# A change to a kernel

A Trainium2 kernel in raw Bass. Each change is traced through the code before it is run; then its result is given, and at the end why.

## The inputs

The reference program's inputs, by name, type and shape:

~~~text
x: float32 [8, 224, 512]
ctx_1024: float32 [8, 750, 512]
mask_BxSxS2_bf0: bool [8, 224, 750]
L0_attn_Wq: float32 [512, 512]
L0_attn_bq: float32 [512]
L0_attn_Wk: float32 [512, 512]
L0_attn_bk: float32 [512]
L0_attn_Wv: float32 [512, 512]
L0_attn_bv: float32 [512]
L0_attn_Wo: float32 [512, 512]
L0_attn_bo: float32 [512]
L0_attn_prior_lambda: float32 []
L0_xattn_Wq: float32 [512, 512]
L0_xattn_Wk: float32 [512, 512]
L0_xattn_Wv: float32 [512, 512]
L0_xattn_Wout: float32 [512, 512]
L0_xattn_b_out: float32 [512]
L0_ffn_We: float32 [8, 512, 512]
L0_ffn_be: float32 [8, 512]
L0_ffn_Wg: float32 [8, 512]
L0_ffn_bg: float32 [8]
~~~

## The kernel

This version passes the check below. Parts that the changes do not touch are left out, as marked.

~~~python
from contextlib import ExitStack
import concourse.bass as bass
from concourse import mybir
F32 = mybir.dt.float32
F32R = mybir.dt.float32r
I32 = mybir.dt.int32
U32 = mybir.dt.uint32
U8 = mybir.dt.uint8
ALU = mybir.AluOpType
ACT = mybir.ActivationFunctionType
B, S, D = 8, 224, 512
H, HD = 16, 32
NE, TOP = 8, 8
P = 128
KC = D // P
HC = P // HD
T = 112
NT = S // T
STEPS = 2 * B
TOKENS = B * S
MT = TOKENS // P
EARLY = 8
GROUPS = ((0, EARLY), (EARLY, MT))
FOURS = ((0, 4), (4, 8), (8, 12), (12, 14))
LOADS = ((0, 8), (8, 10), (10, 12), (12, 14))
ROOT = float(HD) ** 0.5
SCALE = 1.0 / ROOT
EPS = 1e-5
MASKED = -1.0e30
LOWEST = -3.0e38
RSQRT_MAGIC = float(0x5F3759DF)
LT, LC, LV = 3, 4, 5
DRAIN = H + LV
P_RING, W_RING = 4, 4
TURN_SLOTS = {"self": {("x", 0): 0, ("x", 1): 1},
              "cross": {("c", 0): 0, ("c", 1): 1, ("x", 0): 1, ("x", 1): 2}}
ATT_SLOT = (3, 6)
STACK_DMAS = 12
LN_OPS = 15
SELF_SLOT = {"k": 1, "q": 0, "v": 2, "o": 3}
CROSS_SLOT = {"k": 4, "q": 0, "v": 5, "o": 1}
EXPERT_SLOT = (2, 3)
def weight_jobs():
    jobs = []
    for m, slot, eng in (("self_k", 1, "dve"), ("self_q", 0, "dve"), ("self_v", 2, "dve"), ("self_o", 3, "dve"),
                         ("cross_k", 4, "pool"), ("cross_v", 5, "pool"), ("cross_q", 0, "dve"),
                         ("cross_o", 1, "pool"), ("e0", 2, "pool"), ("e1", 3, "pool")):
        jobs += [(m, c, slot, eng) for c in range(KC)]
    return jobs
JOBS = weight_jobs()
JOBS_AT = {}
for _c in range(8):
    JOBS_AT[(0, 2 + _c)] = [16 + _c]
for _c in range(4):
    JOBS_AT.setdefault((B - 1, _c // 2), []).append(24 + _c)
    JOBS_AT[(B - 1, 8 + _c)] = [28 + _c]
for _c in range(8):
    JOBS_AT[(STEPS - 2, 2 * _c)] = [32 + _c]
def fill_pieces(nxt, with_output):
    pieces = []
    if nxt:
        for what in ("c", "x") if nxt == "cross" else ("x",):
            pieces += [(what, f, 0, 4 * T) for f in range(2)]
    if with_output:
        pieces += [("o", h, m, D) for h in range(4) for m in range(6)]
    if nxt:
        pieces += [("p", f, m, S) for f in range(2) for m in range(24)]
        pieces += [("v", t, m, D) for t in range(NT) for m in range(12)]
        pieces += [("p", f, m, S) for f in range(2, 4) for m in range(24)]
    return pieces
def fill_slots(nxt, with_output):
    pieces = fill_pieces(nxt, with_output)
    slots, end, done = [[] for _ in range(H)], {}, 0
    total = sum(p[3] for p in pieces if (p[0], p[1]) not in TURN_SLOTS[nxt])
    first = max(TURN_SLOTS[nxt].values()) + 1
    for what, f, m, cost in pieces:
        if (what, f) in TURN_SLOTS[nxt]:
            n = TURN_SLOTS[nxt][(what, f)]
        else:
            n = first + done * (H - first) // total
            done += cost
        slots[n].append((what, f, m))
        end[(what, f)] = n
    return slots, end
def last_fill_slots():
    slots, end = [[] for _ in range(H)], {}
    for what, first in (("o", 0), ("O", 9)):
        for h in range(4):
            for m in range(6):
                slots[first + h].append((what, h, m))
            end[(what, h)] = first + h
    for t in range(EARLY):
        end[("t", t)] = 5 + t // 2
    for g in range(2):
        end[("l", g)] = 14 + g
    for (what, f), n in end.items():
        if what in ("t", "l"):
            slots[n].append((what, f, 0))
    return slots, end
def schedule(nxt, with_output):
    slots, end = fill_slots(nxt, with_output) if nxt else last_fill_slots()
    assert not nxt or end[("p", 3)] == H - 1
    return slots, end
def lo_count(job, eng):
    return sum(JOBS[m][3] == eng for m in range(job + 1))
def decoder_layer(nc, a, out):
    with ExitStack() as ctx:
        def sb(name, shape, dt=F32, stack=ctx):
            return stack.enter_context(nc.sbuf_tensor(name, shape, dt))
        def sem(name):
            return ctx.enter_context(nc.semaphore(name))
        x1_dram = nc.dram_tensor("x1_rows", (B, S, D), F32).ap()
        x2_dram = nc.dram_tensor("x2_rows", (B, S, D), F32).ap()
        w_raw = sb("w_raw", [P, W_RING, D])
        weights = {s: sb(f"weights{s}", [P, 2, KC, D], F32R) for s in EXPERT_SLOT}
        ident = sb("ident", [P, P])
        qkv_bias = sb("qkv_bias", [P, 3, KC])
        late_bias = sb("late_bias", [T, NT, S])
        lam = sb("lam", [T, 1])
        mask_u8 = sb("mask_u8", [T, NT, S], U8)
        mask_bias = sb("mask_bias", [T, NT, S])
        out_bias = sb("out_bias", [T, 2, D])
        residual = sb("residual", [T, NT, D])
        rows = sb("rows", [T, NT, D])
        stats = sb("stats", [T, NT, 6])
        mean_var = sb("mean_var", [T, NT, 2])
        var_eps = sb("var_eps", [T, NT])
        rstd = sb("rstd", [T, NT])
        newton = sb("newton", [T, NT])
        neg_mean_rstd = sb("neg_mean_rstd", [T, NT])
        neg_max = sb("neg_max", [T, P_RING, NT])
        row_sum = sb("row_sum", [T, P_RING, NT])
        recip = sb("recip", [T, P_RING, NT])
        gate_raw = sb("gate_raw", [P, KC, NE])
        gate_w = sb("gate_w", [P, 2, KC, NE], F32R)
        gate_bias = sb("gate_bias", [P, NE])
        iota = sb("iota", [P, NE])
        attn = ExitStack()
        for s in (4, 5, 0):
            weights[s] = sb(f"weights{s}", [P, 2, KC, D], F32R, attn)
        src_x = sb("src_x", [P, 2, KC, S], F32R, attn)
        src_c = sb("src_c", [P, 2, KC, S], F32R, attn)
        nat_x = sb("nat_x", [T, NT, D], F32, attn)
        nat_c = sb("nat_c", [T, NT, D], F32, attn)
        qk = sb("qk", [P, 4, 2 * S], F32R, attn)
        values_next = sb("values_next", [T, NT, D], F32, attn)
        values = sb("values", [T, NT, D], F32, attn)
        probs = sb("probs", [T, P_RING, NT, S], F32, attn)
        probs_t = sb("probs_t", [T, 2, NT * S], F32, attn)
        stacks = [sb(f"stack{w}", [3 * HD, HC, 2, 2 * S], F32R, attn) for w in range(2)]
        attended = sb("attended", [P, 2, KC, S], F32R, attn)
        weights[1] = sb("weights1", [P, 2, KC, D], F32R, attn)
        attn.close()
        moe = ctx.enter_context(ExitStack())
        acc = sb("acc", [P, MT, D], F32, moe)
        logits_t = sb("logits_t", [NE, TOKENS], F32, moe)
        logits = sb("logits", [P, MT, NE], F32, moe)
        top = sb("top", [P, MT, TOP], F32, moe)
        top_at = sb("top_at", [P, MT, TOP], U32, moe)
        top_f = sb("top_f", [P, MT, 2], F32, moe)
        pair_w = sb("pair_w", [P, 4, MT], F32, moe)
        one_hot = sb("one_hot", [P, 2, MT, NE], F32, moe)
        gates = sb("gates", [P, MT, NE], F32, moe)
        gate_hl = sb("gate_hl", [P, MT, 3 * NE], F32R, moe)
        x2t = sb("x2t", [P, MT, 2, KC, P], F32R, moe)
        be_raw = sb("be_raw", [3 * NE, D], F32, moe)
        be_lo = sb("be_lo", [3 * NE, D], F32R, moe)
        be_stack = sb("be_stack", [3 * NE, D], F32R, moe)
        gates_t = sb("gates_t", [3 * NE, TOKENS], F32R, moe)
        m_stats = sb("m_stats", [P, MT, 6], F32, moe)
        m_mean_var = sb("m_mean_var", [P, MT, 2], F32, moe)
        m_var = sb("m_var", [P, MT], F32, moe)
        m_rstd = sb("m_rstd", [P, MT], F32, moe)
        m_newton = sb("m_newton", [P, MT], F32, moe)
        m_shift = sb("m_shift", [P, MT], F32, moe)
        def bank(name):
            return ctx.enter_context(nc.psum_tensor(name, [P, 512], F32))
# ... lines 178 to 214 left out
        def head(i, n):
            return i * H + n + 1
        def copies(i, n):
            if n < 0:
                i, n = i - 1, n + H
            if n % 4 == 3:
                return copied_act, i * (H // 4) + n // 4 + 1
            return copied_dve, i * (H - H // 4) + n - n // 4 + 1
        def wait_alone(eng, *waits):
            waits = [(semaphore, value if isinstance(value, int) else eng.snap(eng.to_reg(value)))
                     for semaphore, value in waits]
            eng.wait_ge(ident_in, 16)
            for semaphore, value in waits:
                eng.wait_ge(semaphore, value)
        def cross(kind):
            return kind == "cross"
        def key_tiles(kind, qt):
            return qt + 1 if cross(kind) else NT
        def turned_at(kind, qt, kt):
            if cross(kind) and kt == 1:
                return S
            return kt * S + qt * T
        def turned_cols(kind):
            return S + T if cross(kind) else NT * S
        def slots_of(kind):
            return CROSS_SLOT if cross(kind) else SELF_SLOT
        def sources(kind):
            return (src_x, src_c) if cross(kind) else (src_x, src_x)
        def projection_bias(kind, what, c):
            return qkv_bias[:, {"q": 0, "k": 1, "v": 2}[what], c:c + 1]
        FILLS = (("k", 0), ("q", 0), ("k", 1), ("q", 1))
        PLANE = {"q": 0, "k": 2}
        def three_passes(ps, stationary, moving):
            steps = [(sl, ml, c) for c in range(KC) for sl, ml in ((0, 0), (0, 1), (1, 0))]
            return [(ps, stationary(sl, c), moving(ml, c), n == 0, n == len(steps) - 1)
                    for n, (sl, ml, c) in enumerate(steps)]
        def run(matmuls):
            last = None
            for ps, lhs, rhs, first, end in matmuls:
                last = nc.tensor.matmul(ps, lhs, rhs, start=first, stop=end)
            return last
        def projection(kind, f):
            what, unit = FILLS[f]
            w = weights[slots_of(kind)[what]]
            src = sources(kind)[0 if what == "q" else 1]
            found = []
            for cc in range(2):
                o = P * (2 * unit + cc)
                found += three_passes(proj_bank[f % 2][:, cc * S:cc * S + S],
                                      lambda hl, c: w[:, hl, c, o:o + P], lambda hl, c: src[:, hl, c, :])
            return found
        def pe_turn_source(pe, s, kind, what, f):
            if what == "c":
                nat, done = nat_c, c_turned
                if f == 0:
                    pe.wait_ge(c_in, (s - B) * 16 + 16)
            else:
                nat, done = nat_x, x_turned
                if f == 0:
                    pe.wait_ge(x_in, s * 16 + 16)
            if what == "x" and cross(kind):
                pe.wait_ge(c_lo, (s - B) * 2 + f + 1)
            elif not (isinstance(s, int) and s == 0):
                pe.wait_ge(qk_lo, s * 4 - 1 + f)
            for cc in range(2):
                for t in range(NT):
                    last = nc.tensor.transpose(proj_bank[f % 2][:, cc * S + t * T:cc * S + t * T + T],
                                               nat[:, t, (2 * f + cc) * P:(2 * f + cc + 1) * P], ident[0:T, 0:T])
            last.then_inc(done, 1)
        def pe_projection_piece(pe, s, kind, f, at):
            if at == 0:
                if f < 2:
# ... lines 287 to 289 left out
                    pe_wait_weights(pe, kind, FILLS[f][0], s)
                    if not isinstance(s, int) or s >= 3:
                        pe.wait_ge(rows_added, (s - 3) * 2 + f + 1)
                else:
# ... lines 294 to 297 left out
        def pe_wait_weights(pe, kind, what, s):
            first = {("self", "k"): 0, ("self", "q"): 0, ("self", "v"): 0, ("self", "o"): 0,
                     ("cross", "k"): B, ("cross", "q"): B, ("cross", "v"): B, ("cross", "o"): B}[(kind, what)]
            if isinstance(s, int) and s == first:
                job = max(m for m, j in enumerate(JOBS) if j[0] == f"{kind}_{what}")
                pe.wait_ge(w_lo[JOBS[job][3]], lo_count(job, JOBS[job][3]))
        def value_fill(kind, t):
            w = weights[slots_of(kind)["v"]]
            src = sources(kind)[1]
            return three_passes(proj_bank[t][0:T, :], lambda hl, c: src[:, hl, c, t * T:t * T + T],
                                lambda hl, c: w[:, hl, c, :])
        def pe_value_piece(pe, s, kind, t, at):
            if at == 0:
                if t == 0:
                    pe_wait_weights(pe, kind, "v", s)
                pe.wait_ge(qk_lo, s * 4 + t + 1)
            last = run(value_fill(kind, t)[at:at + 1])
            if at == 11:
                last.then_inc(v_full, 1)
        def pe_scores(pe, i, kind, n):
            unit, slot = divmod(n, 8)
            c, j = divmod(slot, HC)
            st, o = stacks[unit], c * S
            if slot == 0:
                pe.wait_ge(stacked[unit], i * 16 * STACK_DMAS + 16 * STACK_DMAS)
            if not (isinstance(i, int) and i == 0 and n < 2):
                pe.wait_ge(biased, head(i, n - 2))
            for qt in range(NT):
                w = key_tiles(kind, qt) * T
                last = nc.tensor.matmul(score_bank[n % 2][0:T, qt * S:qt * S + w],
                                        st[:, j, 0, o + qt * T:o + qt * T + T], st[:, j, 1, o:o + w],
                                        start=True, stop=True)
            last.then_inc(scored, 1)
        def pe_turn_probs(pe, i, kind, n):
            pe.wait_ge(normed, head(i, n))
            if not (isinstance(i, int) and i == 0 and n < 2):
                pe.wait_ge(*copies(i, n - 2))
            for qt in range(NT):
                for kt in range(key_tiles(kind, qt)):
                    o = turned_at(kind, qt, kt)
                    last = nc.tensor.transpose(turn_bank[n % 2][0:T, o:o + T],
                                               probs[:, n % P_RING, qt, kt * T:kt * T + T], ident[0:T, 0:T])
            last.then_inc(turned, 1)
        def pe_values(pe, i, kind, n):
            unit, slot = divmod(n, 8)
            c, j = divmod(slot, HC)
            if slot == 0 and not (isinstance(i, int) and i == 0):
                pe.wait_ge(att_lo, i * 2 + unit - 1)
            if slot == 0:
                pe.wait_ge(v_placed[unit], i * 16 + 16)
            pe.wait_ge(*copies(i, n))
            for kt in range(NT):
                q0 = T if cross(kind) and kt == 1 else 0
                o = turned_at(kind, q0 // T, kt)
                last = nc.tensor.matmul(value_bank[unit][HD * j:HD * j + HD, c * S + q0:c * S + S],
                                        values[:, kt, n * HD:n * HD + HD], probs_t[:, n % 2, o:o + S - q0],
                                        start=kt == 0, stop=kt == NT - 1)
            last.then_inc(pv_done, 1)
        def pe_output_piece(pe, k, kind, h, m, banks_read):
# ... lines 357 to 365 left out
            w = weights[slots_of(kind)["o"]]
            fill = three_passes(proj_bank[t][0:T, :], lambda hl, c: attended[:, hl, c, t * T:t * T + T],
                                lambda hl, c: w[:, hl, c, :])
            last = run(fill[6 * half + m:6 * half + m + 1])
            if m == 5 and half == 1:
                last.then_inc(o_full, 1)
            elif m == 5 and t == 1:
                last.then_inc(att_half_read, 1)
        def pe_piece(pe, i, kinds, piece):
            before2, before, _, nxt = kinds
            what, f, m = piece
            if what in ("c", "x"):
                pe_turn_source(pe, i + 1, nxt, what, f)
            elif what == "p":
                pe_projection_piece(pe, i + 1, nxt, f, m)
            elif what == "v":
                pe_value_piece(pe, i + 1, nxt, f, m)
            elif what == "o":
                pe_output_piece(pe, i - 2, before2, f, m, (x_lo, i * 2 + 3) if nxt else (qk_lo, i * 4 + 3))
            elif what == "O":
                pe_output_piece(pe, i - 1, before, f, m, (m_lo, EARLY - 1))
            elif what == "t":
                pe_turn_tile(pe, f)
            elif what == "l":
                pe_logits(pe, f)
        def pe_step(pe, i, kinds):
            before2, before, kind, nxt = kinds
            pieces, _ = schedule(nxt, before2)
            for n in range(H if nxt else DRAIN):
                if n < H - 1:
                    pe_scores(pe, i, kind, n + 1)
                elif nxt:
                    pe_scores(pe, i + 1, nxt, 0)
                if n - LT < 0:
                    if before:
                        pe_turn_probs(pe, i - 1, before, n - LT + H)
                elif n - LT < H:
                    pe_turn_probs(pe, i, kind, n - LT)
                if n - LV >= 0:
                    pe_values(pe, i, kind, n - LV)
                elif before:
                    pe_values(pe, i - 1, before, n - LV + H)
                if n < H:
                    for piece in pieces[n]:
                        pe_piece(pe, i, kinds, piece)
                if n == H + 1:
                    pe_turn_logits(pe, 0)
        def act_split(act, dst_hi, ps, bias):
            if bias is None:
                return nc.scalar.activation(dst_hi, ps, ACT.Copy)
            return nc.scalar.activation(dst_hi, ps, ACT.Identity, bias=bias)
        def dve_split(dst_lo, ps, bias, src_hi):
            if bias is None:
                return nc.vector.tensor_tensor(dst_lo, ps, src_hi, ALU.subtract)
            return nc.vector.scalar_tensor_tensor(dst_lo, ps, bias, src_hi, ALU.add, ALU.subtract)
        def source_split(eng, s, kind, f, is_context, is_act):
            dst, hi_done, lo_done, full = ((src_c, c_hi, c_lo, c_turned) if is_context
                                           else (src_x, x_hi, x_lo, x_turned))
            j = s - B if is_context else s
            ps = proj_bank[f % 2][:, 0:2 * S].rearrange("p (c n) -> p c n", c=2)
            if is_act:
                eng.wait_ge(full, j * 2 + f + 1)
                act_split(eng, dst[:, 0, 2 * f:2 * f + 2, :], ps, None).then_inc(hi_done, 1)
            else:
                eng.wait_ge(hi_done, j * 2 + f + 1)
                dve_split(dst[:, 1, 2 * f:2 * f + 2, :], ps, None, dst[:, 0, 2 * f:2 * f + 2, :]).then_inc(lo_done, 1)
        def projection_split(eng, s, kind, f, is_act):
# ... lines 433 to 435 left out
            if is_act:
                eng.wait_ge(qk_full, s * 4 + f + 1)
                if not (isinstance(s, int) and s == 0 and unit == 0):
                    eng.wait_ge(stacked[1 - unit], s * 16 * STACK_DMAS + (16 * STACK_DMAS if unit else 0))
            else:
# ... lines 441 to 448 left out
            last.then_inc(qk_hi if is_act else qk_lo, 1)
        def attended_split(eng, i, kind, unit, is_act):
            ps = value_bank[unit][:, 0:2 * S].rearrange("p (c n) -> p c n", c=2)
            if is_act:
                eng.wait_ge(pv_done, head(i, 8 * unit + 7))
                if not (isinstance(i, int) and i == 0):
                    if unit == 0:
                        eng.wait_ge(att_half_read, i)
                    else:
                        eng.wait_ge(o_full, i * 2)
            else:
                eng.wait_ge(att_hi, i * 2 + unit + 1)
            parts = [(slice(0, 2), None)] if cross(kind) else [
                (slice(cc, cc + 1), projection_bias(kind, "v", 2 * unit + cc)) for cc in range(2)]
            for sl, bias in parts:
                at = slice(2 * unit + sl.start, 2 * unit + sl.stop)
                if is_act:
                    last = act_split(eng, attended[:, 0, at, :], ps[:, sl, :], bias)
                else:
                    last = dve_split(attended[:, 1, at, :], ps[:, sl, :], bias, attended[:, 0, at, :])
            last.then_inc(att_hi if is_act else att_lo, 1)
        def act_weight_hi(act, m):
            name, c, slot, _ = JOBS[m]
            act.wait_ge(raw_in[m % W_RING], 16 * (m // W_RING + 1))
            if c == 0:
                if name in ("cross_q", "cross_o"):
                    act.wait_ge(qk_full, 4 * B)
                if name == "e0":
                    act.wait_ge(v_full, 2 * B)
                if name == "e1":
                    act.wait_ge(o_full, 2 * B)
            nc.scalar.activation(weights[slot][:, 0, c, :], w_raw[:, m % W_RING, :], ACT.Copy).then_inc(w_hi, 1)
        def weight_lo(eng, m, which):
            _, c, slot, _ = JOBS[m]
            eng.wait_ge(w_hi, m + 1)
            e = nc.vector if which == "dve" else nc.gpsimd
            e.tensor_tensor(weights[slot][:, 1, c, :], w_raw[:, m % W_RING, :], weights[slot][:, 0, c, :],
                            ALU.subtract).then_inc(w_lo[which], 1)
        def act_exp(act, i, kind, n):
            r = n % P_RING
            act.wait_ge(biased, head(i, n))
            for qt in range(NT):
                w = key_tiles(kind, qt) * T
                last = nc.scalar.activation(probs[:, r, qt, 0:w], probs[:, r, qt, 0:w], ACT.Exp,
                                            bias=neg_max[:, r, qt:qt + 1], scale=-1.0,
                                            accum_out=row_sum[:, r, qt:qt + 1])
            last.then_inc(exp_done, 1)
        def copy_turned(eng, i, kind, n, is_act):
            eng.wait_ge(turned, head(i, n))
            if not (isinstance(i, int) and i == 0 and n < 2):
                eng.wait_ge(pv_done, head(i, n - 2))
            w = turned_cols(kind)
            if is_act:
                nc.scalar.activation(probs_t[:, n % 2, 0:w], turn_bank[n % 2][0:T, 0:w], ACT.Copy).then_inc(copied_act, 1)
            else:
                nc.vector.tensor_copy(probs_t[:, n % 2, 0:w], turn_bank[n % 2][0:T, 0:w]).then_inc(copied_dve, 1)
        def act_values(act, s, t):
            act.wait_ge(v_full, s * 2 + t + 1)
            if t == 0 and not (isinstance(s, int) and s == 0):
                for unit in range(2):
                    act.wait_ge(v_placed[unit], s * 16)
            nc.scalar.activation(values_next[:, t, :], proj_bank[t][0:T, :], ACT.Copy).then_inc(v_copied, 1)
        def fill_done(eng, i, nxt, what, f, is_act):
            if what in ("c", "x"):
                source_split(eng, i + 1, nxt, f, what == "c", is_act)
            elif what == "p":
                projection_split(eng, i + 1, nxt, f, is_act)
            elif what == "v" and is_act:
                act_values(eng, i + 1, f)
            elif what == "t":
                tile_split(eng, f, is_act)
            elif what == "l" and is_act:
                act_logits(eng, f)
        def act_norm_rows(act, i):
            act.wait_ge(ln_step, i * LN_OPS + LN_OPS)
            for t in range(NT):
                last = nc.scalar.activation(rows[:, t, :], rows[:, t, :], ACT.Identity,
                                            bias=neg_mean_rstd[:, t:t + 1], scale=rstd[:, t:t + 1])
            last.then_inc(rows_normed, 1)
        def act_step(act, i, kinds):
            before2, before, kind, nxt = kinds
            _, end = schedule(nxt, before2)
            for n in range(H if nxt else DRAIN):
                for m in JOBS_AT.get((i, n), []) if isinstance(i, int) else []:
                    act_weight_hi(act, m)
                if n < H:
                    act_exp(act, i, kind, n)
                m = n - LC
                if m % 4 == 3 and m < H:
                    if m >= 0:
                        copy_turned(act, i, kind, m, True)
                    elif before:
                        copy_turned(act, i - 1, before, m + H, True)
                for (what, f), slot in end.items():
                    if slot == n:
                        fill_done(act, i, nxt, what, f, True)
                if before and n == ATT_SLOT[0]:
                    attended_split(act, i - 1, before, 0, True)
                if before and n == ATT_SLOT[1]:
                    attended_split(act, i - 1, before, 1, True)
                if before2 and n == end[("o", 3)] + 8:
                    act_norm_rows(act, i - 2)
                if not nxt and n == H - 2:
                    attended_split(act, i, kind, 0, True)
                if not nxt and n == end[("O", 3)] + 7:
                    act_norm_rows(act, i - 1)
            if not nxt:
                attended_split(act, i, kind, 1, True)
        def dve_bias_max(dve, i, kind, n):
            r = n % P_RING
            if n == 0 and cross(kind):
                dve.wait_ge(bias_ready, i - B + 1)
            if n == 8 and cross(kind):
                dve.wait_ge(bias_doubled, (i - B) * 16 + 16)
            if not (isinstance(i, int) and i == 0 and n < P_RING):
                dve.wait_ge(turned, head(i, n - P_RING))
            wait_alone(dve, (scored, head(i, n)))
            bias = mask_bias if cross(kind) and n < 8 else late_bias
            for qt in range(NT):
                w = key_tiles(kind, qt) * T
                last = nc.vector.tensor_tensor_reduce(probs[:, r, qt, 0:w], score_bank[n % 2][0:T, qt * S:qt * S + w],
                                                      bias[:, qt, 0:w], -SCALE, -MASKED * SCALE * 1e-3, ALU.add, ALU.min,
                                                      neg_max[:, r, qt:qt + 1])
            last.then_inc(biased, 1)
        def dve_keep_sum(dve, i, n):
            r = n % P_RING
            dve.wait_ge(exp_done, head(i, n))
            nc.vector.tensor_scalar(row_sum[:, r, :], row_sum[:, r, :], 0.5, None, ALU.max).then_inc(sum_kept, 1)
        def dve_recip(dve, i, kind, n):
            r = n % P_RING
            if cross(kind):
                dve.wait_ge(sum_kept, head(i - B, n))
            else:
                dve.wait_ge(exp_done, head(i, n))
            nc.vector.reciprocal(recip[:, r, :], row_sum[:, r, :]).then_inc(recip_ready, 1)
        def dve_add_rows(dve, i, t):
            if t == 0:
                dve.wait_ge(residual_ready, i + 1)
                if not (isinstance(i, int) and i == 0):
                    dve.wait_ge(rows_stored, i * 16)
            dve.wait_ge(o_full, i * 2 + t + 1)
            nc.vector.tensor_tensor(rows[:, t, :], proj_bank[t][0:T, :], residual[:, t, :],
                                    ALU.add).then_inc(rows_added, 1)
        def rsqrt_ops(var, mean, r, tmp, shift):
            v = nc.vector
            ops = [lambda: v.tensor_scalar(r.bitcast(I32), var.bitcast(I32), 1, None, ALU.logical_shift_right),
                   lambda: v.tensor_scalar(r.bitcast(I32), r.bitcast(I32), -1.0, RSQRT_MAGIC, ALU.mult, ALU.add)]
            for _ in range(3):
                ops += [lambda: v.tensor_tensor(tmp, r, r, ALU.mult),
                        lambda: v.scalar_tensor_tensor(tmp, tmp, -0.5, var, ALU.mult, ALU.mult),
                        lambda: v.scalar_tensor_tensor(r, tmp, 1.5, r, ALU.add, ALU.mult)]
            return ops + [lambda: v.scalar_tensor_tensor(shift, mean, -1.0, r, ALU.mult, ALU.mult)]
        def dve_ln_op(dve, i, k):
            if k == 0:
                dve.wait_ge(rows_added, i * 2 + 2)
                nc.vector.bn_stats(stats[:, 0, :], rows[:, 0, :])
                last = nc.vector.bn_stats(stats[:, 1, :], rows[:, 1, :])
            elif k == 1:
                wait_alone(dve, (ln_step, i * LN_OPS + k))
                nc.vector.bn_aggr(mean_var[:, 0, :], stats[:, 0, :])
                last = nc.vector.bn_aggr(mean_var[:, 1, :], stats[:, 1, :])
            elif k == 2:
                dve.wait_ge(ln_step, i * LN_OPS + k)
                last = nc.vector.tensor_scalar(var_eps[:, :], mean_var[:, :, 1], EPS, None, ALU.add)
            else:
                dve.wait_ge(ln_step, i * LN_OPS + k)
                last = rsqrt_ops(var_eps[:, :], mean_var[:, :, 0], rstd[:, :], newton[:, :],
                                 neg_mean_rstd[:, :])[k - 3]()
            last.then_inc(ln_step, 1)
        def dve_step(dve, i, kinds):
            before2, before, kind, nxt = kinds
            _, end = schedule(nxt, before2)
            for n in range(H if nxt else DRAIN):
                if n < H:
                    dve_bias_max(dve, i, kind, n)
                if n == 0:
                    fill_done(dve, i - 1, kind, "p", 3, False)
                for (what, f), slot in end.items():
                    if slot == n - 1 and (what, f) != ("p", 3):
                        fill_done(dve, i, nxt, what, f, False)
                if before and n == ATT_SLOT[0] + 1:
                    attended_split(dve, i - 1, before, 0, False)
                if before and n == ATT_SLOT[1] + 1:
                    attended_split(dve, i - 1, before, 1, False)
                for m in JOBS_AT.get((i, n), []) if isinstance(i, int) else []:
                    if JOBS[m][3] == "dve":
                        weight_lo(dve, m, "dve")
                summed = (i, kind, n - 1) if n >= 1 else (i - 1, before, H - 1)
                if summed[1] and n <= H and cross(summed[1]):
                    dve_keep_sum(dve, summed[0], summed[2])
                m = n - LC
                if m % 4 != 3 and m < H:
                    if m >= 0:
                        copy_turned(dve, i, kind, m, False)
                    elif before:
                        copy_turned(dve, i - 1, before, m + H, False)
                if summed[1] and n <= H:
                    dve_recip(dve, *summed)
                for (what, f), slot in end.items():
                    if slot == n - 1 and what in ("o", "O") and f >= 2:
                        dve_add_rows(dve, i - 2 if what == "o" else i - 1, f - 2)
                for what, step in (("o", i - 2), ("O", i - 1)):
                    if (what, 3) in end and (what == "O" or before2) and 2 <= n - end[(what, 3)] <= 6:
                        at = n - end[(what, 3)] - 1
                        for k in range((at - 1) * 3, at * 3):
                            dve_ln_op(dve, step, k)
                if not nxt and n == H - 1:
                    attended_split(dve, i, kind, 0, False)
                if not nxt and n == H + 2:
                    gate_logits(dve, 0)
            if not nxt:
                attended_split(dve, i, kind, 1, False)
        def pool_norm(pool, i, kind, n):
            r = n % P_RING
            pool.wait_ge(recip_ready, head(i, n))
            if cross(kind):
                for qt in range(NT):
                    w = key_tiles(kind, qt) * T
                    last = nc.gpsimd.tensor_tensor(probs[:, r, qt, 0:w], probs[:, r, qt, 0:w],
                                                   recip[:, r, qt:qt + 1].broadcast_to((T, w)), ALU.mult)
            else:
                last = nc.gpsimd.tensor_tensor(
                    probs[:, r], probs[:, r],
                    recip[:, r, :].rearrange("p (a b) -> p a b", b=1).broadcast_to((T, NT, S)), ALU.mult)
            last.then_inc(normed, 1)
        def pool_residual(pool, i, kind):
            pool.wait_ge(residual_in, i * 16 + 16)
            b = out_bias[:, 1 if cross(kind) else 0, :].rearrange("p (a b) -> p a b", a=1).broadcast_to((T, NT, D))
            nc.gpsimd.tensor_tensor(residual[:, :, :], residual[:, :, :], b, ALU.add).then_inc(residual_ready, 1)
        def pool_mask(pool, s):
            wait_alone(pool, (mask_in, (s - B) * 16 + 16), (biased, head(s - 1, 7)))
            nc.gpsimd.tensor_scalar(mask_bias[:, :, :], mask_u8[:, :, :], MASKED, None, ALU.mult).then_inc(bias_scaled, 1)
            wait_alone(pool, (bias_scaled, s - B + 1))
            nc.gpsimd.affine_select(out=mask_bias[:, :, :], in_=mask_bias[:, :, :], compare_op=ALU.is_ge,
                                    fill=MASKED, base=0, pattern=[[T, NT], [-1, S]],
                                    channel_multiplier=1).then_inc(bias_ready, 1)
        def pool_step(pool, i, kinds):
            before2, before, kind, nxt = kinds
            for n in range(H):
                pool_norm(pool, i, kind, n)
                for m in JOBS_AT.get((i, n), []) if isinstance(i, int) else []:
                    if JOBS[m][3] == "pool":
                        weight_lo(pool, m, "pool")
                if before and n == 8:
                    pool_residual(pool, i - 1, before)
                if nxt and cross(nxt) and n == 10:
                    pool_mask(pool, i + 1)
        def load_raw(sp, m, src):
            if m >= W_RING:
                eng = JOBS[m - W_RING][3]
                sp.wait_ge(w_lo[eng], lo_count(m - W_RING, eng))
            sp.dma_start(w_raw[:, m % W_RING, :], src).then_inc(raw_in[m % W_RING], 16)
        def load_job(sp, m):
            name, c, _, _ = JOBS[m]
            load_raw(sp, m, a["experts"][int(name[1:]), :, c, :] if name[0] == "e" else a[name][:, c, :])
        def batch_rows(dram, b):
            return dram[b].rearrange("(t p) d -> p t d", p=T)
        def load_sources(sp, s, kind, first):
            if not first:
                sp.wait_ge(x_turned, s * 2)
            if cross(kind):
                sp.wait_ge(rows_stored, (s - B) * 16 + 16)
                sp.dma_start(nat_x[:, :, :], batch_rows(x1_dram, s - B)).then_inc(x_in, 16)
                if not (isinstance(s, int) and s == B):
                    sp.wait_ge(c_turned, (s - B) * 2)
                sp.dma_start(nat_c[:, :, :], a["context"][s - B, 0:S, :].rearrange("(t p) d -> p t d", p=T)).then_inc(c_in, 16)
            else:
                sp.dma_start(nat_x[:, :, :], batch_rows(a["x"], s)).then_inc(x_in, 16)
        def load_residual(sp, i, kind):
            if not (isinstance(i, int) and i == 0):
                sp.wait_ge(rows_added, i * 2)
            src = batch_rows(x1_dram, i - B) if cross(kind) else batch_rows(a["x"], i)
            sp.dma_start(residual[:, :, :], src).then_inc(residual_in, 16)
        def load_mask(sp, s):
            if not (isinstance(s, int) and s == B):
                wait_alone(sp, (bias_scaled, s - B))
            sp.dma_start(mask_u8[:, :, :], a["mask"][s - B, 0:S, 0:S].rearrange("(t p) k -> p t k", p=T)).then_inc(mask_in, 16)
        def stack_unit(sp, s, unit):
            wait_alone(sp, (qk_lo, s * 4 + 2 * unit + 2))
            if unit == 1 or not (isinstance(s, int) and s == 0):
                if not (isinstance(s, int) and s == 0):
                    sp.wait_ge(scored, s * H - (0 if unit else 8))
            for j in range(HC):
                for role, planes in enumerate((slice(0, 3, 2), slice(1, 3), slice(0, 4, 3))):
                    sp.dma_start(stacks[unit][HD * role:HD * role + HD, j, :, :].bitcast(F32),
                                 qk[HD * j:HD * j + HD, planes, :].bitcast(F32)).then_inc(stacked[unit], 16)
        def store_rows(sp, i, kind):
            sp.wait_ge(rows_normed, i + 1)
            dst = batch_rows(x2_dram, i - B) if cross(kind) else batch_rows(x1_dram, i)
            sp.dma_start(dst, rows[:, :, :]).then_inc(rows_stored, 16)
        def place_values(sp, s, unit):
            used = [] if isinstance(s, int) and s == 0 else [(pv_done, head(s - 1, 8 * unit + 7))]
            wait_alone(sp, (v_copied, s * 2 + 2), *used)
            at = slice(unit * D // 2, (unit + 1) * D // 2)
            sp.dma_start(values[:, :, at], values_next[:, :, at]).then_inc(v_placed[unit], 16)
        def double_bias(sp, i):
            wait_alone(sp, (bias_ready, i - B + 1), (biased, i * H))
            sp.dma_start(late_bias[:, :, :], mask_bias[:, :, :]).then_inc(bias_doubled, 16)
        def load_jobs(sp, i, step, lo):
            if isinstance(i, int) and i == step:
                for m in range(lo, lo + W_RING):
                    load_job(sp, m)
        def sp_step(sp, i, kinds, nxt2):
            before2, before, kind, nxt = kinds
            stack_unit(sp, i, 1)
            if cross(kind):
                double_bias(sp, i)
            if not nxt:
                sp.wait_ge(v_full, 2 * STEPS)
                sp.wait_ge(qk_full, 4 * STEPS)
# ... lines 759 to 761 left out
            if nxt2:
                load_sources(sp, i + 2, nxt2, False)
            place_values(sp, i, 1)
            if nxt and cross(nxt):
                load_mask(sp, i + 1)
            load_jobs(sp, i, STEPS - 2, 36)
            if before:
                load_residual(sp, i - 1, before)
            load_jobs(sp, i, 0, 20)
            if nxt:
# ... lines 772 to 780 left out
        M_JOB = 40
        def load_tiles(sp, n):
            lo, hi = LOADS[n]
            sp.wait_ge(rows_stored, 16 * (B + (hi * P + S - 1) // S))
            sp.dma_start(acc[:, lo:hi, :], x2_dram.rearrange("b s d -> (b s) d")[lo * P:hi * P, :].rearrange(
                "(t p) d -> p t d", p=P)).then_inc(acc_in[n], 16)
# ... lines 787 to 806 left out
        M_GROUPS = ((0, 4), (4, 8), (8, 12), (12, 14))
        M_LN = LN_OPS - 1
        FIRST_PAIR = [(e, t) for lo, hi in GROUPS for e in range(2) for t in range(lo, hi)]
        USED_UP = [max(q for q, (e, _) in enumerate(FIRST_PAIR) if e == s) + 1 for s in range(2)]
        def in_turn(before_product):
            for q, (e, t) in enumerate(FIRST_PAIR):
                for step in before_product.get(q, []):
                    step()
                yield q, e, t
        LATE = {"turn2": 4, "logits2": 8, "turn3": 12, "logits3": 13, "gates": 15}
        def tile_bank(t):
            return (proj_bank if t < EARLY else turn_bank)[t % 2]
        def pe_turn_tile(pe, t):
# ... lines 820 to 822 left out
            if t < 2:
                pe.wait_ge(rows_added, 2 * (STEPS - 3) + t + 1)
            elif t in (EARLY, EARLY + 1):
                pe.wait_ge(*copies(STEPS - 1, H - 2 + t - EARLY))
            else:
# ... lines 828 to 831 left out
        def pe_logits(pe, g):
            lo, hi = FOURS[g]
            pe.wait_ge(m_lo, hi)
            if g == 0:
                pe.wait_ge(gate_lo, 1)
            pe.wait_ge(rows_added, 2 * (STEPS - 2 if g < 2 else STEPS - 1) + g % 2 + 1)
            run(three_passes(proj_bank[g % 2][0:NE, 0:(hi - lo) * P], lambda hl, c: gate_w[:, hl, c, :],
                             lambda hl, c: x2t[:, lo:hi, hl, c, :])).then_inc(logits_full, 1)
        def pe_turn_logits(pe, group):
            pe.wait_ge(logits_copied, 2 * group + 2)
            lo, hi = GROUPS[group]
            for t in range(lo, hi):
                last = nc.tensor.transpose(proj_bank[0][:, (t - lo) * NE:(t - lo) * NE + NE],
                                           logits_t[:, t * P:t * P + P], ident[0:NE, 0:NE])
            last.then_inc(logits_turned, 1)
        def pe_last_output(pe, half):
            for h in (2 * half, 2 * half + 1):
                for m in range(6):
                    pe_output_piece(pe, STEPS - 1, "cross", h, m, (logits_added, 1 - h))
        def pe_experts(pe):
# ... lines 852 to 856 left out
            pe.wait_ge(att_lo, 2 * STEPS)
            def product(q, t, bank_at, slot):
                pe.wait_ge(combined, q + 1)
                run(three_passes(product_bank[bank_at][:, :], lambda hl, c: x2t[:, t, hl, c, :],
                                 lambda hl, c: weights[EXPERT_SLOT[slot]][:, hl, c, :])).then_inc(product_full, 1)
            def expert(q0, slot, weights_split):
                pe.wait_ge(w_lo["pool"], weights_split)
                for t in range(MT):
                    product(q0 + t, t, (slot * MT + t) % 4, slot)
            base = lo_count(M_JOB - 1, "pool") - 2 * KC
            pe.wait_ge(w_lo["pool"], base + 2 * KC)
# ... lines 868 to 888 left out
            for t in range(MT):
                if t >= 2:
                    pe.wait_ge(bias_added, t - 1)
                nc.tensor.matmul(proj_bank[t % 2][:, :], gates_t[:, t * P:t * P + P], be_stack[:, :],
                                 start=True, stop=True).then_inc(bias_full, 1)
            for s in range(2):
                expert((NE - 2 + s) * MT, s, (NE // 2 - 1) * 2 * KC + base + (s + 1) * KC)
        def tile_split(eng, t, is_act):
            ps = tile_bank(t)[:, :].rearrange("p (c n) -> p c n", c=KC)
            if is_act:
                if t == 0:
                    eng.wait_ge(stacked[1], 16 * STACK_DMAS * STEPS)
                if t == EARLY:
                    eng.wait_ge(v_placed[1], 16 * STEPS)
                eng.wait_ge(m_turned, t + 1)
                nc.scalar.activation(x2t[:, t, 0, :, :], ps, ACT.Copy).then_inc(m_hi, 1)
            else:
                eng.wait_ge(m_hi, t + 1)
                nc.vector.tensor_tensor(x2t[:, t, 1, :, :], ps, x2t[:, t, 0, :, :], ALU.subtract).then_inc(m_lo, 1)
        def act_logits(act, g):
            lo, hi = FOURS[g]
            act.wait_ge(logits_full, g + 1)
            nc.scalar.activation(logits_t[:, lo * P:hi * P], proj_bank[g % 2][0:NE, 0:(hi - lo) * P],
                                 ACT.Copy).then_inc(logits_copied, 1)
        def act_pair_exp(act, group):
            lo, hi = GROUPS[group]
            act.wait_ge(pair_diff, group + 1)
            nc.scalar.activation(pair_w[:, 1, lo:hi], pair_w[:, 0, lo:hi], ACT.Exp).then_inc(pair_exp, 1)
        def act_experts(act):
            for t in (EARLY, EARLY + 1):
                tile_split(act, t, True)
            act_pair_exp(act, 0)
            act_norm_rows(act, STEPS - 1)
            for g in (2, 3):
                for t in range(*LOADS[g]):
                    tile_split(act, t, True)
                act_logits(act, g)
            act_pair_exp(act, 1)
# ... lines 927 to 943 left out
        def pool_experts(pool):
            with pool.Fori(0, NE // 2 - 1) as it:
                for m in range(2 * KC):
                    c, s = m % KC, m // KC
                    pool.wait_ge(w_hi, it * 2 * KC + M_JOB + m + 1)
                    w = weights[EXPERT_SLOT[s]]
                    nc.gpsimd.tensor_tensor(w[:, 1, c, :], w_raw[:, m % W_RING, :], w[:, 0, c, :],
                                            ALU.subtract).then_inc(w_lo["pool"], 1)
        def gate_logits(dve, group):
            lo, hi = GROUPS[group]
            dve.wait_ge(logits_turned, group + 1)
            nc.vector.tensor_tensor(
                logits[:, lo:hi, :], proj_bank[0][:, 0:(hi - lo) * NE].rearrange("p (t e) -> p t e", e=NE),
                gate_bias[:, :].rearrange("p (a e) -> p a e", a=1).broadcast_to((P, hi - lo, NE)),
                ALU.add).then_inc(logits_added, 1)
        def dve_experts(dve):
            links = [0]
            def link(instruction):
                links[0] += 1
                instruction.then_inc(gate_step, 1)
                dve.wait_ge(gate_step, links[0])
            def spread(x, tiles):
                return x.rearrange("p (a b) -> p a b", b=1).broadcast_to((P, tiles.stop - tiles.start, NE))
            def gate_first(g):
                tiles = slice(*GROUPS[g])
                dve.wait_ge(logits_added, g + 1)
                for t in range(*GROUPS[g]):
                    last = nc.vector.max(top[:, t, :], logits[:, t, :])
                link(last)
                nc.vector.tensor_tensor(pair_w[:, 0, tiles], top[:, tiles, 1], top[:, tiles, 0],
# ... lines 974 to 994 left out
            def stack_biases():
                dve.wait_ge(be_in, 48)
                nc.vector.tensor_copy(be_lo[:, :], be_raw[:, :]).then_inc(be_step, 1)
                dve.wait_ge(be_step, 1)
                nc.vector.tensor_copy(be_stack[:, :], be_lo[:, :]).then_inc(be_step, 1)
                dve.wait_ge(be_step, 2)
                nc.vector.tensor_tensor(be_lo[:, :], be_raw[:, :], be_stack[:, :], ALU.subtract).then_inc(be_step, 1)
            def combine(q, t, bank_at, gate_at):
                dve.wait_ge(product_full, q + 1)
                dve.wait_ge(combined, q + 4)
                return nc.vector.scalar_tensor_tensor(acc[:, t, :], product_bank[bank_at][:, :], gate_at, acc[:, t, :],
                                                      ALU.mult, ALU.add)
            for t in (EARLY, EARLY + 1):
                tile_split(dve, t, False)
            gate_first(0)
            gate_second(0)
# ... lines 1011 to 1016 left out
            for q, e, t in in_turn({
                    LATE["turn2"]: [lambda t=t: tile_split(dve, t, False) for t in (10, 11)],
                    LATE["turn3"]: [lambda t=t: tile_split(dve, t, False) for t in (12, 13)],
                    LATE["gates"]: [lambda: gate_logits(dve, 1), lambda: gate_first(1), lambda: gate_second(1),
                                    stack_biases]}):
# ... lines 1022 to 1034 left out
            def ln_link(instruction):
                steps[0] += 1
                instruction.then_inc(m_ln, 1)
                dve.wait_ge(m_ln, steps[0])
# ... lines 1039 to 1072 left out
        def _(sp):
            load_sources(sp, 0, "self", True)
            sp.dma_start(ident[:, :], a["ident"]).then_inc(ident_in, 16)
            for m in range(4):
# ... lines 1077 to 1087 left out
            sp.dma_start(iota[:, :], a["iota"].rearrange("(a d) -> a d", a=1).broadcast_to((P, NE))).then_inc(gate_in, 16)
            load_sources(sp, 1, "self", False)
            for m in range(8, 12):
                load_job(sp, m)
# ... lines 1092 to 1098 left out
        def _(pool):
            pool.wait_ge(consts_in, 16 * 7)
            nc.gpsimd.tensor_scalar(late_bias[:, :, :], late_bias[:, :, :], lam[:, 0:1], ROOT, ALU.mult, ALU.mult).then_inc(prior_ready, 1)
            steps(pool, lambda i, kinds, nxt2: pool_step(pool, i, kinds))
            pool_residual(pool, STEPS - 1, "cross")
            pool_experts(pool)
        @block.scalar
        def _(act):
            for f in range(2):
                fill_done(act, -1, "self", "x", f, True)
            for m in range(0, 8):
                act_weight_hi(act, m)
            act.wait_ge(consts_in, 16 * 7)
            fill_done(act, -1, "self", "p", 0, True)
            fill_done(act, -1, "self", "p", 1, True)
            for m in range(8, 12):
                act_weight_hi(act, m)
            act.wait_ge(gate_in, 48)
            nc.scalar.activation(gate_w[:, 0, :, :], gate_raw[:, :, :], ACT.Copy).then_inc(gate_hi, 1)
            for t in range(NT):
                fill_done(act, -1, "self", "v", t, True)
            fill_done(act, -1, "self", "p", 2, True)
            fill_done(act, -1, "self", "p", 3, True)
            for m in range(12, 16):
                act_weight_hi(act, m)
# ... lines 1124 to 1126 left out
        def _(dve):
            for f in range(2):
                fill_done(dve, -1, "self", "x", f, False)
            for m in range(0, 8):
                weight_lo(dve, m, "dve")
            dve.wait_ge(consts_in, 16 * 7)
            fill_done(dve, -1, "self", "p", 0, False)
            fill_done(dve, -1, "self", "p", 1, False)
            for m in range(8, 12):
                weight_lo(dve, m, "dve")
            dve.wait_ge(gate_hi, 1)
            nc.vector.tensor_tensor(gate_w[:, 1, :, :], gate_raw[:, :, :], gate_w[:, 0, :, :], ALU.subtract).then_inc(gate_lo, 1)
            fill_done(dve, -1, "self", "p", 2, False)
            for m in range(12, 16):
                weight_lo(dve, m, "dve")
# ... lines 1142 to 1145 left out
        def _(pe):
            pe.wait_ge(ident_in, 16)
            for what, f, m, _ in fill_pieces("self", False):
                pe_piece(pe, -1, (None, None, None, "self"), (what, f, m))
            pe_scores(pe, 0, "self", 0)
            steps(pe, lambda i, kinds, nxt2: pe_step(pe, i, kinds))
            pe_experts(pe)
def _prior(np):
    at = np.arange(S, dtype=np.float32)
    delta = np.abs(at[:, None] - at[None, :])
    total = np.zeros_like(delta)
    for p, w, sigma in zip((1.0, 30.0), (0.8, 0.4), (0.5, 2.0)):
        total = total + np.float32(w) * np.exp(-(delta - np.float32(p)) ** 2 / np.float32(2.0 * sigma ** 2))
    return total.astype(np.float32)
def kernel(**inputs):
    import numpy as np
    import concourse.bacc as bacc
    from concourse.bass_utils import run_bass_kernel_spmd
    def chunks(w):
        return np.ascontiguousarray(np.asarray(w).T.reshape(KC, P, -1).transpose(1, 0, 2))
    def columns(b):
        return np.ascontiguousarray(np.asarray(b).reshape(KC, P).T)
# ... lines 1168 to 1180 left out
    }
    nc = bacc.Bacc("TRN2", target_bir_lowering=False, num_devices=1)
    named, aps = {}, {}
    for name, value in arrays.items():
        value = np.ascontiguousarray(value)
        named[f"in_{name}"] = value
        aps[name] = nc.dram_tensor(f"in_{name}", value.shape, mybir.dt.from_np(value.dtype), kind="ExternalInput").ap()
    out = nc.dram_tensor("out_rows", (B, S, D), F32, kind="ExternalOutput").ap()
# ... lines 1189 to 1192 left out
~~~

## The check

Each version is built for the chip and then run in the instruction-level simulator with its race detector on. The run must end, and the outputs must be finite and agree with the reference within bounds. A version can fail by a data race, a semaphore race, a deadlock, NaN or inf, wrong values, a read of memory that it has not written, or a refusal by the build. The simulator fills memory that was never written with NaN and refuses most reads of bytes that still belong to an earlier tile. The race detector takes semaphore waits and drains, with what follows from them, as order. Queue order serves between TensorE's matmuls and transposes, except in the row-tile case below; on another engine it does not order a compute instruction's write after an earlier compute instruction's read, whatever the distance. It also counts as data races, when nothing orders them, two engines on one PSUM bank and 32-partition quadrant, reads included; two matmuls from different row tiles of one tiling mode into one bank and quadrant; and two Pool instructions in which different Q7 cores both read or both write the same 16 partitions, the cores being counted from each operand's start partition. A wait on an engine's compute instruction covers its earlier compute instructions. Most reads of SBUF or PSUM bytes last written under another tensor's name are refused, padding included.

## Change 1, to the kernel above

~~~diff
--- before.py
+++ after.py
@@ -34,7 +34,8 @@
 P_RING, W_RING = 4, 4
 TURN_SLOTS = {"self": {("x", 0): 0, ("x", 1): 1},
               "cross": {("c", 0): 0, ("c", 1): 1, ("x", 0): 1, ("x", 1): 2}}
-ATT_SLOT = (3, 6)
+OUT_SLOTS = (2, 5)
+ATT_SLOT = (3, 5)
 STACK_DMAS = 12
 LN_OPS = 15
 SELF_SLOT = {"k": 1, "q": 0, "v": 2, "o": 3}
@@ -70,12 +71,15 @@
     return pieces
 def fill_slots(nxt, with_output):
     pieces = fill_pieces(nxt, with_output)
-    slots, end, done = [[] for _ in range(H)], {}, 0
-    total = sum(p[3] for p in pieces if (p[0], p[1]) not in TURN_SLOTS[nxt])
-    first = max(TURN_SLOTS[nxt].values()) + 1
+    slots, end = [[] for _ in range(H)], {}
+    rest = [p for p in pieces if p[0] in ("p", "v")]
+    total, done = sum(p[3] for p in rest), 0
+    first = OUT_SLOTS[1] if with_output else OUT_SLOTS[0]
     for what, f, m, cost in pieces:
-        if (what, f) in TURN_SLOTS[nxt]:
+        if what in ("c", "x"):
             n = TURN_SLOTS[nxt][(what, f)]
+        elif what == "o":
+            n = OUT_SLOTS[0] + (f * 6 + m) * (OUT_SLOTS[1] - OUT_SLOTS[0]) // 24
         else:
             n = first + done * (H - first) // total
             done += cost
@@ -101,6 +105,8 @@
     slots, end = fill_slots(nxt, with_output) if nxt else last_fill_slots()
     assert not nxt or end[("p", 3)] == H - 1
     return slots, end
+def leaves_at(end, n):
+    return [fill for fill, slot in end.items() if slot + (fill == ("p", 2)) == n]
 def lo_count(job, eng):
     return sum(JOBS[m][3] == eng for m in range(job + 1))
 def decoder_layer(nc, a, out):
@@ -539,9 +545,8 @@
                         copy_turned(act, i, kind, m, True)
                     elif before:
                         copy_turned(act, i - 1, before, m + H, True)
-                for (what, f), slot in end.items():
-                    if slot == n:
-                        fill_done(act, i, nxt, what, f, True)
+                for what, f in leaves_at(end, n):
+                    fill_done(act, i, nxt, what, f, True)
                 if before and n == ATT_SLOT[0]:
                     attended_split(act, i - 1, before, 0, True)
                 if before and n == ATT_SLOT[1]:
@@ -621,15 +626,6 @@
             for n in range(H if nxt else DRAIN):
                 if n < H:
                     dve_bias_max(dve, i, kind, n)
-                if n == 0:
-                    fill_done(dve, i - 1, kind, "p", 3, False)
-                for (what, f), slot in end.items():
-                    if slot == n - 1 and (what, f) != ("p", 3):
-                        fill_done(dve, i, nxt, what, f, False)
-                if before and n == ATT_SLOT[0] + 1:
-                    attended_split(dve, i - 1, before, 0, False)
-                if before and n == ATT_SLOT[1] + 1:
-                    attended_split(dve, i - 1, before, 1, False)
                 for m in JOBS_AT.get((i, n), []) if isinstance(i, int) else []:
                     if JOBS[m][3] == "dve":
                         weight_lo(dve, m, "dve")
@@ -644,6 +640,15 @@
                         copy_turned(dve, i - 1, before, m + H, False)
                 if summed[1] and n <= H:
                     dve_recip(dve, *summed)
+                if n == 0:
+                    fill_done(dve, i - 1, kind, "p", 3, False)
+                for what, f in leaves_at(end, n - 1):
+                    if (what, f) != ("p", 3):
+                        fill_done(dve, i, nxt, what, f, False)
+                if before and n == ATT_SLOT[0] + 1:
+                    attended_split(dve, i - 1, before, 0, False)
+                if before and n == ATT_SLOT[1] + 1:
+                    attended_split(dve, i - 1, before, 1, False)
                 for (what, f), slot in end.items():
                     if slot == n - 1 and what in ("o", "O") and f >= 2:
                         dve_add_rows(dve, i - 2 if what == "o" else i - 1, f - 2)
~~~

### Trace

1. The diff, hunk by hunk.
- Constants: `OUT_SLOTS = (2, 5)` is new and `ATT_SLOT` goes from (3, 6) to (3, 5). This touches when `attended` and `value_bank` are read and when `att_hi` and `att_lo` rise.
- `fill_slots`: output pieces get slots of their own. Projection and value pieces spread over the slots from `first`, which is 5 with output and 2 without. This touches `proj_bank` use, `qk_full`, `v_full`, `o_full`.
- `leaves_at(end, n)`: lists fills whose slot equals n, with ("p", 2) counted one slot later.
- `act_step`: uses `leaves_at(end, n)`.
- `dve_step`, two hunks: the fill splits and attended splits move below the weight, sum, copy and reciprocal work, and the fills come from `leaves_at(end, n - 1)`.

2. Slots with output, by hand. `rest` costs 4·24·224 = 21504 for "p" and 24·512 = 12288 for "v", so `total` = 33792. With output, `first` = 5 and n = 5 + done·11 // 33792.
- "o": 2 + index·3 // 24. Index 0 gives slot 2, index 11 slot 3, index 17 slot 4, index 23 slot 4. So `end[("o", 3)]` = 4.
- ("p", 0): last done 5152, 1.68, slot 6.
- ("p", 1): last done 10528, 3.43, slot 8.
- ("v", 0): last done 16384, 5.33, slot 10.
- ("v", 1): last done 22528, 7.33, slot 12.
- ("p", 2): last done 23040 + 23·224 = 28192; 28192·11 = 310112, over 33792 gives 9.18, slot 14.
- ("p", 3): last done 33568, 10.93, slot 15. The assert `end[("p", 3)] == H - 1` holds.

3. Slots without output: `first` = 2, factor 14. ("p", 2): 28192·14 / 33792 = 11.68, slot 13. ("p", 3): 13.9, slot 15, so the assert holds again. The turn pieces of "cross" end at slot 2, and cross steps with output begin projections at 5.

4. Does the later output work block PE against ACT? `attended_split(act, i - 1, before, 0, True)` at n = 3 waits `att_half_read` for i - 1, raised in the output's first half, at index 11, slot 3. `pe_output_piece` is partly left out. The printed PE work at n = 3 before those pieces needs `biased`, `normed` and `att_lo` of earlier heads only. Unit 1 at n = 5 waits `o_full` of (i - 1)·2, met by slot 4, and `pv_done` of head 15 of the previous step, which PE issues at n = 4 because n - LV + H = 15. Those are both earlier than ACT's n = 5, and `pe_values` for unit 0 at n = 5 needs the unit 0 `att_lo` from DVE at n = 4. No cycle shows there.

5. Do the first projections at slot 5 get their rows? PE waits `rows_added, (s - 3) * 2 + f + 1`. Both `dve_add_rows` come at DVE n = 5, since indices 17 and 23 both end in slot 4. They need `o_full` from PE slot 4 and `residual_ready`, raised a step earlier for i - 2. The layer norm runs at n = 6 to 10 and `act_norm_rows` at n = 12, all inside H = 16.

6. Does moving DVE's block below the copy and reciprocal hold anything up? At n = 0 DVE now does `copy_turned` of the previous step's head 12 (turned by PE at n = 15 of that step) and the reciprocal of head 15 (ACT's exp, also earlier) before the split of ("p", 3). Neither depends on that split. The waits inside the moved calls travel with them: `source_split`, `projection_split` and `attended_split` hold their own `wait_ge` lines.

7. Does every fill still leave on both engines? Follow ("p", 2). ACT, without output: slot 13 + 1 = 14, done at n = 14. DVE uses `leaves_at(end, n - 1)`, so it does this at n = 15, the last value of `range(H if nxt else DRAIN)` with H = 16. That closes for steps 0 and 1, whose `before2` is empty.

With output: slot 14 + 1 = 15. ACT runs ("p", 2) at n = 15, together with ("p", 3). DVE needs n - 1 = 15, that is n = 16, but the loop over a step with `nxt` stops at n = 15. At n = 15 the list is for 14, and 14 + 1 is not 14.

Is the split picked up elsewhere? The next step's n = 0 calls only `fill_done(dve, i - 1, kind, "p", 3, False)`. The next step's own `end` concerns s + 1. At n = 0, `leaves_at(end, -1)` is empty. So DVE never performs ("p", 2) for any step with both `nxt` and `before2`.

8. What the missing split costs in counts. `projection_split` ends with `last.then_inc(qk_hi if is_act else qk_lo, 1)`, so `qk_lo` should gain 4 per source step s.
- s = 0 comes from the prologue (3 splits) plus ("p", 3) at step 0, n = 0: 4.
- s = 1 and s = 2 are filled in steps 0 and 1, without output: 12 in all.
- s = 3 is filled in step 2, with `before2` set: ("p", 0) makes 13, ("p", 1) 14, ("p", 2) nothing, and ("p", 3) at step 3, n = 0 makes 15.

The middle lines of `projection_split` are left out; the increment line printed is one per call.

9. Who waits for the 16th?
- SP in step 3: `stack_unit(sp, i, 1)` with `wait_alone(sp, (qk_lo, s * 4 + 2 * unit + 2))`, 3·4 + 4 = 16.
- PE in step 3, slot 1: `pe_turn_source` for s = 4, f = 1 has `pe.wait_ge(qk_lo, s * 4 - 1 + f)`, again 16.

Could a later increment supply it? The next `qk_lo` comes from ("p", 0) of s = 4. Its matmuls stand on PE's queue at slot 5, behind that waiting transpose at slot 1. ACT and DVE at ("x", 1) wait for `x_turned` and `x_hi`, which come from that same transpose. So 15 is final, and all queues stop. `steps` is left out, but rolled or unrolled it calls these printed bodies, and `before2` must be set once output of step i - 2 exists.

10. Remaining places, briefly. ("p", 2) read one slot later by ACT uses bank 0 while ("p", 3) fills bank 1, and the next user of bank 0, ("x", 0), waits `qk_lo` 4s - 1, which at s = 4 is 15. With the split missing, that count is met by ("p", 3) instead; no DVE read of bank 0 exists then, and ACT's read precedes its ("p", 3) split, which precedes DVE's. No earlier conflict follows. There is no growth in memory and no new operand.

11. Weighing. The lost DVE split is certain on every schedule and stops the run in step 3, since waits at 16 meet a count of 15. Nothing in steps 0 to 2 shows a race before it. The forecast is a run that hangs with PE and SP waiting on `qk_lo`.

Verdict before the run: it deadlocks (chance of passing: 3 in 100).

### Result

The version deadlocked.

~~~text
DeadlockException: Deadlock detected!
simulate(): machine quiescent with 16 timeline(s) still parked — deadlock:
  Core 0: DVE waits for ACT, ACT waits for PE, PE waits for DVE.
  The program has branches, so an instruction said to be still to come may never run.
  Core 0: DVE is stuck at I-3710 (TensorTensor, kernel.py:425): x_hi (Sem115) is 9 and must be >= 10. ACT I-1993 (Activation, kernel.py:421) adds 1 on each pass of its loop, and ACT is stuck in that loop at I-2002; 13 more instructions would add to it.
  Core 0: ACT is stuck at I-2002 (Activation, kernel.py:421): x_turned (Sem114) is 9 and must be >= 10. PE I-7882 (Matmult, kernel.py:287) adds 1 o
~~~

## Trying a fix

Steps 7 to 9 found it. `DVE` wanting `x_hi` 10 and `ACT` wanting `x_turned` 10, both at 9, are `source_split` with s = 4, f = 1. `PE` is cut off in the message. The delay in `leaves_at` needs a bound for slot 14.

~~~diff
--- before.py
+++ after.py
@@ -107,5 +107,5 @@
     return slots, end
 def leaves_at(end, n):
-    return [fill for fill, slot in end.items() if slot + (fill == ("p", 2)) == n]
+    return [fill for fill, slot in end.items() if slot + (fill == ("p", 2) and slot < H - 2) == n]
 def lo_count(job, eng):
     return sum(JOBS[m][3] == eng for m in range(job + 1))
~~~

With output, `("p", 2)` now leaves at 14 on ACT and 15 on DVE, so `qk_lo` gains four per source. Without output, slot 13 still leaves at 14 and 15. The ACT wait on `stacked[0]` comes one slot earlier, but the kernel before the change had it at 14 too. The risk is a fault hidden after step 3, from `OUT_SLOTS`, `ATT_SLOT` or the moved DVE block in cross or last steps; the printed waits show none. Chance of passing: 84 in 100.

The patched version passed the check.

The run confirms that bounding the delay ends the deadlock; the patched version was not run on a chip. It is a cure: no wait is added or loosened, and the missing DVE split now runs. It gives up the one-slot delay of ("p", 2) in steps with output, and keeps it in steps without output. The new slots and the moved DVE block passed together, so neither is proven alone.

## Why change 1 failed

The deciding rule comes from the code: an increment dropped by a loop bound leaves a wait unmet when every later increment that could make up the count stands behind that wait. Before the change, `slot == n - 1` added no delay, so slot 14 left at DVE's n = 15, the last trip. A chip would hang too; the Trainium skill's debugging page lists unsatisfiable semaphore waits as a cause (not run on a chip).

The trace in hindsight. Step 7 decided it, and steps 8 and 9 carried the count to the ("x", 1) transpose. Step 4's list of PE's waits at n = 3 is wrong: head 14 of the previous step is no slot 0, so there is no `att_lo` wait there, and the wait on `copies` of that head is missing. Its conclusion stands, since DVE makes that copy at n = 2. Step 5's list of what `dve_add_rows` needs leaves out its wait on `rows_stored`, and the place of the `store_rows` call in SP's step is not printed. Steps 7 to 9 rested on the left-out `steps` for which steps have `before2`, and step 8 on the partly left-out `projection_split`. Step 4's count for `att_half_read` rested partly on `pe_output_piece`. The patched version's pass, which keeps the new slots and the moved DVE block, supports the closings of steps 4, 5 and 6 in the simulator. Step 10's reading of the missing split was not tested separately.

To carry over. When a change delays one entry of a slot table, add that delay to the consumer's own offset and compare the sum with the last loop trip for every variant of the table. If it falls outside, look for a carry-over into the next step and recount the semaphore the dropped call should have raised.
